# A change to a kernel

A Trainium2 kernel in Tile for eight cores. Each change is traced through the code before it is run; then its result is given, and at the end why.

## The inputs

From the reference program:

~~~python
kernel_name = 'mk_seq_preln_d1_jaxref_r4_83dd5b'
~~~

The reference program's inputs, by name, type and shape, before any split over the cores:

~~~text
L0_attn_hidden_states: bfloat16 [2, 1024, 512]
L0_attn_Wq: bfloat16 [512, 2048]
L0_attn_Wk: bfloat16 [512, 512]
L0_attn_Wv: bfloat16 [512, 512]
L0_attn_Wo: bfloat16 [2048, 512]
L0_attn_bo: bfloat16 [512]
L0_ffn_weight: bfloat16 [512, 512]
L0_ffn_scale: bfloat16 [512]
L0_ffn_expert_masks: bfloat16 [32, 512, 512]
L0_ffn_router_w: bfloat16 [32, 512]
~~~

## The kernel

This version passes the check below.

~~~python
import math
import numpy as np
import ml_dtypes
from concourse import bass, mybir
from concourse.masks import make_identity
BF = mybir.dt.bfloat16
F32 = mybir.dt.float32
F16 = mybir.dt.float16
U32 = mybir.dt.uint32
A = mybir.AluOpType
AF = mybir.ActivationFunctionType
AX = mybir.AxisListType
G8 = [list(range(8))]
T, D, H, DH, E, CAP = 1024, 512, 16, 128, 32, 32
EPS = 1e-5
BIG = 1500.0
def input_shard_spec():
    return {
        "L0_attn_Wq": (None, ("core_b", "hbm")),
        "L0_attn_Wk": (None, ("core_b", "hbm")),
        "L0_attn_Wv": (None, ("core_b", "hbm")),
        "L0_ffn_weight": ("hbm", None),
        "L0_ffn_scale": ("hbm",),
        "L0_ffn_expert_masks": (None, "hbm", None),
    }
def _split3(a):
    bf = ml_dtypes.bfloat16
    a = a.astype(np.float64)
    p = []
    for _ in range(3):
        v = a.astype(np.float32).astype(bf)
        p.append(v)
        a = a - v.astype(np.float64)
    return p
def _consts():
    bf = ml_dtypes.bfloat16
    inv = 1.0 / 10000.0 ** (np.arange(0, DH, 2, dtype=np.float32) / DH)
    fr = np.arange(T, dtype=np.float32)[:, None] * inv[None, :].astype(np.float32)
    fr = np.repeat(fr, 2, axis=-1).T
    cs = np.stack([np.cos(fr), np.sin(fr)], 1).astype(np.float16)
    pos = np.arange(T)
    lk = np.zeros((9, T), np.float32)
    for s in range(3):
        lk[2 * s] = (pos // 256) * 256
        lk[2 * s + 1] = pos % 256
        lk[6 + s] = 1.0
    rq = np.zeros((4, 9, 4, T), np.float32)
    for g in range(4):
        for h in range(4):
            sl = np.float32(2.0) ** np.float32(-(4 * g + h + 1) * 8.0 / H)
            sp = _split3(np.array([sl]))
            ap = _split3(-(float(sl) * pos))
            for s in range(3):
                rq[g, 2 * s, h] = np.float32(sp[s][0])
                rq[g, 2 * s + 1, h] = np.float32(sp[s][0])
                rq[g, 6 + s, h] = ap[s].astype(np.float32)
    rot = np.zeros((128, 128), np.float32)
    for k in range(64):
        rot[2 * k + 1, 2 * k] = -1.0
        rot[2 * k, 2 * k + 1] = 1.0
    tri = np.triu(np.ones((128, 128), np.float32), 1)
    mats = np.concatenate([rot, tri, np.ones((128, 128), np.float32)], 1)
    return cs, lk.astype(bf), rq.reshape(4, 9, 4 * T).astype(bf), mats.astype(bf)
def _segments(p):
    tiles, cur, base = [], [], 0
    q0 = 512 * p
    js = list(range(4 * p + 4))
    for a in range(0, len(js), 2):
        segs, off = [], 0
        for j in js[a:a + 2]:
            qlo = max(q0, 128 * j)
            n = q0 + 512 - qlo
            segs.append((j, qlo, n, off))
            off += n
        tiles.append((base, off, segs))
        base += off
    return tiles, base
def kernel(tc, ins, outs):
    nc = tc.nc
    x = ins["L0_attn_hidden_states"]
    out = outs[0]
    cs_np, lk_np, rq_np, mats_np = _consts()
    cs_d = nc.inline_tensor(cs_np, name="rope_cs")
    lk_d = nc.inline_tensor(lk_np, name="alibi_l")
    rq_d = nc.inline_tensor(rq_np, name="alibi_r")
    mats_d = nc.inline_tensor(mats_np, name="mats")
    pid = nc.partition_id()
    bidx = pid // 4
    gidx = pid % 4
    pair = (pid // 2) * 2
    half = pid % 2
    from contextlib import ExitStack
    with ExitStack() as es:
        const = es.enter_context(tc.sbuf_pool(name="const", bufs=1))
        work = es.enter_context(tc.sbuf_pool(name="work", bufs=2))
        ps = es.enter_context(tc.psum_pool(name="ps", bufs=2))
        xt4 = [work.tile([128, 4, 512], BF, name=f"xt{i}", tag=t, bufs=1) for i, t in ((0, "P"), (1, "PT"))]
        xt = [xt4[i // 4][:, i % 4, :] for i in range(8)]
        for i in range(8):
            nc.sync.dma_start(out=xt[i], in_=x[bass.ds(bidx, 1), 128 * i:128 * (i + 1), :].rearrange("b t d -> (b t) d"))
        wk = const.tile([128, 4, 128], BF, name="wk")
        nc.scalar.dma_start(out=wk[:], in_=ins["L0_attn_Wk"].rearrange("(k p) n -> p k n", p=128))
        wq = work.tile([128, 4, 512], BF, name="wq", tag="y", bufs=1)
        nc.scalar.dma_start(out=wq[:], in_=ins["L0_attn_Wq"].rearrange("(k p) n -> p k n", p=128))
        wv = const.tile([128, 4, 128], BF, name="wv")
        nc.scalar.dma_start(out=wv[:], in_=ins["L0_attn_Wv"].rearrange("(k p) n -> p k n", p=128))
        mats = const.tile([128, 384], BF, name="mats")
        nc.scalar.dma_start(out=mats[:], in_=mats_d[:, :])
        cs = const.tile([128, 2, T], F16, name="cs")
        nc.scalar.dma_start(out=cs[:], in_=cs_d[:, :, :])
        lk = const.tile([64, T], BF, name="lk")
        rq = const.tile([64, 4, T], BF, name="rq")
        for r in range(2):
            nc.sync.dma_start(out=lk[32 * r:32 * r + 9, :], in_=lk_d[:, :])
            nc.sync.dma_start(out=rq[32 * r:32 * r + 9, :, :].rearrange("k h t -> k (h t)"),
                              in_=rq_d[bass.ds(gidx, 1), :, :].rearrange("g k n -> (g k) n"))
        wgt = const.tile([128, 2, 512], BF, name="wgt")
        nc.sync.dma_start(out=wgt[:], in_=ins["L0_ffn_weight"].rearrange("(a p) i -> p a i", p=128))
        scl = const.tile([128, 2], BF, name="scl")
        with nc.allow_non_contiguous_dma("tiny"):
            nc.sync.dma_start(out=scl[:], in_=ins["L0_ffn_scale"].rearrange("(a p) -> p a", p=128))
        rw = const.tile([32, 512], BF, name="rw")
        nc.sync.dma_start(out=rw[:], in_=ins["L0_ffn_router_w"][:, :])
        bo = const.tile([128, 512], BF, name="bo")
        nc.sync.dma_start(out=bo[:], in_=ins["L0_attn_bo"][:].unsqueeze(0).to_broadcast([128, 512]))
        xo = [const.tile([128, 512], BF, name=f"xo{p}") for p in range(2)]
        for p in range(2):
            for b in range(2):
                nc.sync.dma_start(out=xo[p][64 * b:64 * b + 64, :],
                                  in_=x[b, bass.ds(pid * 64 + 512 * p, 64), :])
        wo = const.tile([128, 16, 512], BF, name="wo")
        nc.sync.dma_start(out=wo[:], in_=ins["L0_attn_Wo"].rearrange("(k p) n -> p k n", p=128))
        mt = ins["L0_ffn_expert_masks"].rearrange("e o i -> (e o) i")
        W = [[const.tile([128, 8, 256], BF, name=f"w{k}_{c}") for c in range(4)] for k in range(4)]
        for c in range(4):
            for k in range(4):
                nc.sync.dma_start_transpose(out=W[k][c][:].rearrange("p e o -> p (e o)").unsqueeze(1),
                                            in_=mt[2048 * c:2048 * (c + 1), 128 * k:128 * (k + 1)])
        idn = const.tile([128, 128], BF, name="idn")
        make_identity(nc, idn[:])
        idf = const.tile([128, 128], F32, name="idf")
        nc.gpsimd.tensor_copy(out=idf[:], in_=idn[:])
        idh = const.tile([128, 128], F16, name="idh")
        nc.gpsimd.tensor_copy(out=idh[:], in_=idn[:])
        iof = const.tile([128, E * CAP], F16, name="iof")
        nc.gpsimd.iota(iof[:], pattern=[[1, E * CAP]], base=0, channel_multiplier=0, allow_small_or_imprecise_dtypes=True)
        iop = const.tile([128, 8], F32, name="iop")
        nc.gpsimd.iota(iop[:], pattern=[[128, 8]], base=0, channel_multiplier=1, allow_small_or_imprecise_dtypes=True)
        ioe = const.tile([128, E], F32, name="ioe")
        nc.gpsimd.iota(ioe[:], pattern=[[1, E]], base=0, channel_multiplier=0, allow_small_or_imprecise_dtypes=True)
        nhalf = const.tile([128, 1], F32, name="nhalf")
        nc.gpsimd.memset(nhalf[:], -0.5)
        m30 = const.tile([128, 1], F32, name="m30")
        nc.gpsimd.memset(m30[:], -30.0)
        rot, tri, ones = mats[:, 0:128], mats[:, 128:256], mats[:, 256:384]
        def ln_stats(src, tag):
            st = work.tile([128, 6], F32, name="st", tag="st" + tag)
            nc.vector.bn_stats(out=st[:], in_=src)
            mv = work.tile([128, 2], F32, name="mv", tag="mv" + tag)
            nc.vector.bn_aggr(out=mv[:], in_=st[:])
            ve = work.tile([128, 2], F32, name="ve", tag="ve" + tag)
            nc.vector.tensor_scalar(out=ve[:, 0:1], in0=mv[:, 1:2], scalar1=EPS, scalar2=None, op0=A.add)
            nc.gpsimd.tensor_tensor(out=ve[:, 1:2], in0=ve[:, 0:1], in1=nhalf[:], op=A.pow)
            return mv, ve
        xT = [work.tile([128, 4, 512], BF, name=f"xT{c}", tag=f"hc{c}", bufs=1) for c in range(2)]
        for i in range(8):
            mv, ve = ln_stats(xt[i], "a")
            xn = work.tile([128, 512], BF, name="xn", tag="xn")
            nc.vector.tensor_scalar(out=xn[:], in0=xt[i], scalar1=mv[:, 0:1], scalar2=ve[:, 1:2], op0=A.subtract, op1=A.mult)
            pt = ps.tile([128, 4, 128], BF, name="pt", tag="m")
            for k in range(4):
                nc.tensor.transpose(pt[:, k, :], xn[:, 128 * k:128 * (k + 1)], idn[:])
            nc.vector.tensor_copy(out=xT[i // 4][:, :, 128 * (i % 4):128 * (i % 4 + 1)], in_=pt[:])
        qT = [[const.tile([128, 512], BF, name=f"qT{h}_{c}") for c in range(2)] for h in range(4)]
        kT = [const.tile([128, 512], BF, name=f"kT{c}") for c in range(2)]
        v1 = [const.tile([128, 130], BF, name=f"v1_{i}") for i in range(8)]
        def proj_rope(dst, w, c):
            s = ps.tile([128, 1024], F32, name="s", tag="s")
            for k in range(4):
                nc.tensor.matmul(s[:, 0:512], w[:, k, :], xT[c][:, k, :], start=(k == 0), stop=(k == 3))
            qb = work.tile([128, 512], BF, name="qb", tag="qb")
            nc.scalar.copy(out=qb[:], in_=s[:, 0:512])
            nc.tensor.matmul(s[:, 512:1024], rot, qb[:], start=True, stop=True)
            nc.vector.tensor_tensor(out=dst[:], in0=qb[:], in1=cs[:, 0, 512 * c:512 * (c + 1)], op=A.mult)
            t2 = work.tile([128, 512], BF, name="t2", tag="t2")
            nc.vector.tensor_tensor(out=t2[:], in0=s[:, 512:1024], in1=cs[:, 1, 512 * c:512 * (c + 1)], op=A.mult)
            nc.vector.tensor_tensor(out=dst[:], in0=dst[:], in1=t2[:], op=A.add)
        def vproj(c):
            for i in range(4):
                pv = ps.tile([128, 512], F32, name="pv", tag="m")
                for k in range(4):
                    nc.tensor.matmul(pv[:, 0:128], xT[c][:, k, 128 * i:128 * (i + 1)], wv[:, k, :], start=(k == 0), stop=(k == 3))
                nc.vector.tensor_copy(out=v1[4 * c + i][:, 0:128], in_=pv[:, 0:128])
                nc.gpsimd.memset(v1[4 * c + i][:, 128:129], 1.0)
        def attn_unit(p, h, mine):
            tiles, ncol = _segments(p)
            pT = work.tile([128, 3328], BF, name="pT", tag="pT")
            col = {}
            for ti, (base, n, segs) in enumerate(tiles):
                s = ps.tile([128, 1024], F32, name="s", tag="s")
                two = segs[1][3] == 512
                def alibi(si):
                    j, qlo, w_, off = segs[si]
                    r = 32 * si if two else 0
                    nc.tensor.matmul(s[:, off:off + w_], lk[r:r + 9, 128 * j:128 * (j + 1)], rq[r:r + 9, h, qlo:qlo + w_],
                                     start=True, stop=False)
                def qk(si):
                    j, qlo, w_, off = segs[si]
                    nc.tensor.matmul(s[:, off:off + w_], kT[j // 4][:, 128 * (j % 4):128 * (j % 4 + 1)],
                                     qT[h][p][:, qlo - 512 * p:qlo - 512 * p + w_], start=False, stop=True)
                if two:
                    alibi(0); alibi(1); qk(0); qk(1)
                else:
                    alibi(0); qk(0); alibi(1); qk(1)
                for j, qlo, w_, off in segs:
                    col[j] = (base + off, qlo)
                if ti % 2 == 0:
                    th = work.tile([128, 2048], F32, name="th", tag="th")
                    b0 = base
                nc.scalar.activation(out=th[:, base - b0:base - b0 + n], in_=s[:, 0:n], func=AF.Tanh, scale=1.0 / (30.0 * math.sqrt(DH)))
                if ti % 2 == 1:
                    nc.scalar.activation(out=pT[:, b0:base + n], in_=th[:, 0:base + n - b0], func=AF.Exp, scale=30.0, bias=m30[:])
                    for j, qlo, w_, off in tiles[ti - 1][2] + segs:
                        if qlo == 128 * j:
                            cb = col[j][0]
                            nc.gpsimd.affine_select(out=pT[:, cb:cb + 128], in_=pT[:, cb:cb + 128], pattern=[[1, 128]],
                                                    compare_op=A.is_ge, fill=0.0, base=0, channel_multiplier=-1)
            cx = ps.tile([128, 4, 256], F32, name="cx", tag="c", bufs=1)
            for qt in range(4):
                nj = 4 * p + qt + 1
                for j in range(nj):
                    cb, qlo = col[j]
                    o = cb + 512 * p + 128 * qt - qlo
                    nc.tensor.matmul(cx[:, qt, 0:129], pT[:, o:o + 128], v1[j][:, 0:129], start=(j == 0), stop=(j == nj - 1))
            rc = work.tile([128, 4, 1], F32, name="rc", tag="rc")
            nc.vector.reciprocal(out=rc[:], in_=cx[:, :, 128:129])
            cb_ = work.tile([128, 4, 128], BF, name="cbf", tag="cbf")
            nc.vector.tensor_tensor(out=cb_[:], in0=cx[:, :, 0:128], in1=rc[:].to_broadcast([128, 4, 128]), op=A.mult)
            pt = ps.tile([128, 4, 128], BF, name="pt2", tag="m")
            for qt in range(4):
                nc.tensor.transpose(pt[:, qt, :], cb_[:, qt, :], idn[:])
            nc.vector.tensor_copy(out=mine[:, :, 64 * h:64 * h + 64], in_=pt[:].rearrange("p a b -> p (a b)").rearrange("p (s t) -> p s t", t=64))
        wqT = const.tile([128, 4, 256], BF, name="wqT")
        def ffn_weights():
            pos = work.tile([128, 512], BF, name="pos", tag="xn")
            wn = wgt
            sc32 = work.tile([128, 2], F32, name="sc32", tag="sc32", bufs=1)
            nc.gpsimd.tensor_copy(out=sc32[:], in_=scl[:])
            for a in range(2):
                neg = work.tile([128, 512], BF, name="neg", tag="qb")
                nc.vector.tensor_scalar(out=pos[:], in0=wgt[:, a, :], scalar1=0.25, scalar2=sc32[:, a:a + 1], op0=A.is_gt, op1=A.mult)
                nc.vector.tensor_scalar(out=neg[:], in0=wgt[:, a, :], scalar1=-0.25, scalar2=sc32[:, a:a + 1], op0=A.is_lt, op1=A.mult)
                nc.vector.tensor_tensor(out=wn[:, a, :], in0=pos[:], in1=neg[:], op=A.subtract)
                pt = ps.tile([128, 4, 128], BF, name="pt3", tag="m")
                for k in range(4):
                    nc.tensor.transpose(pt[:, k, :], wn[:, a, 128 * k:128 * (k + 1)], idn[:])
                nc.vector.tensor_copy(out=wqT[:, :, 128 * a:128 * (a + 1)], in_=pt[:])
            i = 0
            for c in range(4):
                for k in range(4):
                    eng = nc.gpsimd if i % 8 in (1, 4, 6) else nc.vector
                    i += 1
                    eng.tensor_tensor(out=W[k][c][:], in0=W[k][c][:], in1=wqT[:, k, :].unsqueeze(1).to_broadcast([128, 8, 256]), op=A.mult)
        rwT = const.tile([128, 4, 32], F32, name="rwT")
        def router_weights():
            pt = ps.tile([128, 4, 128], BF, name="pt4", tag="m")
            for k in range(4):
                nc.tensor.transpose(pt[:, k, 0:32], rw[:, 128 * k:128 * (k + 1)], idn[0:32, 0:32])
            nc.vector.tensor_copy(out=rwT[:], in_=pt[:, :, 0:32])
        def post(p, every):
            px = ps.tile([128, 512], F32, name="px", tag="m")
            for r in range(4):
                for h in range(4):
                    for b in range(2):
                        nc.tensor.matmul(px[64 * b:64 * b + 64, :], every[:, 4 * b + r, 64 * h:64 * h + 64], wo[:, 4 * r + h, :],
                                         start=(r == 0 and h == 0), stop=(r == 3 and h == 3), tile_position=(0, 64 * b))
            xb = work.tile([128, 512], F32, name="xb", tag="xb", bufs=1)
            nc.gpsimd.tensor_tensor(out=xb[:], in0=xo[p][:], in1=bo[:], op=A.add)
            x1 = xb
            nc.vector.tensor_tensor(out=x1[:], in0=px[:], in1=xb[:], op=A.add)
            mv, ve = ln_stats(x1[:], "b")
            hf = x1
            nc.vector.tensor_scalar(out=hf[:], in0=x1[:], scalar1=mv[:, 0:1], scalar2=ve[:, 1:2], op0=A.subtract, op1=A.mult)
            hp = work.tile([128, 264], F32, name="hp", tag="hp")
            nc.scalar.copy(out=hp[:, 0:256].bitcast(BF), in_=hf[:])
            meta = hp[:, 256:260]
            ht = work.tile([128, 4, 128], F32, name="ht", tag="ht", bufs=1)
            pt = ps.tile([128, 4, 128], F32, name="pt5", tag="m")
            for k in range(4):
                nc.tensor.transpose(pt[:, k, :], hf[:, 128 * k:128 * (k + 1)], idf[:])
            nc.vector.tensor_copy(out=ht[:], in_=pt[:])
            pl = ps.tile([128, 512], F32, name="pl", tag="m")
            for k in range(4):
                nc.tensor.matmul(pl[:, 0:32], ht[:, k, :], rwT[:, k, :], start=(k == 0), stop=(k == 3))
            lg = work.tile([128, 32], F32, name="lg", tag="lg")
            nc.vector.tensor_copy(out=lg[:], in_=pl[:, 0:32])
            mx = work.tile([128, 8], F32, name="mx", tag="mx")
            ix = work.tile([128, 8], U32, name="ix", tag="ix")
            nc.vector.max_with_indices(out_max=mx[:], out_indices=ix[:], in_=lg[:])
            nm = work.tile([128, 1], F32, name="nm", tag="nm")
            nc.vector.tensor_scalar(out=nm[:], in0=mx[:, 0:1], scalar1=-1.0, scalar2=None, op0=A.mult)
            ex = work.tile([128, 32], F32, name="ex", tag="ex")
            sm = work.tile([128, 1], F32, name="sm", tag="sm")
            nc.scalar.activation(out=ex[:], in_=lg[:], func=AF.Exp, bias=nm[:], accum_out=sm[:])
            nc.vector.reciprocal(out=meta[:, 0:1], in_=sm[:])
            nc.vector.tensor_copy(out=meta[:, 1:2], in_=ix[:, 0:1])
            nc.vector.reciprocal(out=meta[:, 2:3], in_=ve[:, 1:2])
            nc.vector.tensor_copy(out=meta[:, 3:4], in_=mv[:, 0:1])
            nc.vector.memset(hp[:, 260:264], 0.0)
            return hp
        def moe(p, ev):
            pr = work.tile([128, 2, 264], F32, name="pr", tag="pr")
            nc.sync.dma_start(out=pr[:], in_=ev[bass.ds(pair, 2), :, :].rearrange("r p f -> p r f"))
            meta = [pr[:, j, 256:260] for j in range(2)]
            pr = [pr[:, j, 0:256].bitcast(BF) for j in range(2)]
            oh = work.tile([128, 2, 32], BF, name="oh", tag="oh")
            for j in range(2):
                nc.vector.tensor_scalar(out=oh[:, j, :], in0=ioe[:], scalar1=meta[j][:, 1:2], scalar2=None, op0=A.is_equal)
            pk = ps.tile([128, 512], F32, name="pk", tag="m")
            nc.tensor.matmul(pk[:, 0:32], tri, oh[:, 0, :], start=True, stop=True)
            nc.tensor.matmul(pk[:, 32:64], ones, oh[:, 0, :], start=True, stop=False)
            nc.tensor.matmul(pk[:, 32:64], tri, oh[:, 1, :], start=False, stop=True)
            rk = work.tile([128, 2], F32, name="rk", tag="rk")
            sc = work.tile([128, 2, 32], F32, name="scr", tag="scr")
            for j in range(2):
                nc.vector.tensor_tensor_reduce(out=sc[:, j, :], in0=pk[:, 32 * j:32 * j + 32], in1=oh[:, j, :], scale=1.0, scalar=0.0,
                                               op0=A.mult, op1=A.add, accum_out=rk[:, j:j + 1])
            return pr, meta, rk
        def moe_round(p, pr, meta, rk, base):
            sl = work.tile([128, 2], F32, name="sl", tag="sl")
            ov = work.tile([128, 2], F32, name="ov", tag="ov")
            P = work.tile([128, 2, E * CAP], BF, name="P", tag="P", bufs=1)
            slh = work.tile([128, 2], F16, name="slh", tag="slh")
            nc.vector.tensor_scalar(out=ov[:], in0=rk[:], scalar1=base + CAP - 0.5, scalar2=BIG, op0=A.is_gt, op1=A.mult)
            for j in range(2):
                nc.vector.tensor_scalar(out=sl[:, j:j + 1], in0=meta[j][:, 1:2], scalar1=float(CAP), scalar2=ov[:, j:j + 1], op0=A.mult, op1=A.add)
            nc.vector.tensor_tensor(out=slh[:], in0=sl[:], in1=rk[:], op=A.add)
            nc.vector.tensor_tensor(out=sl[:], in0=sl[:], in1=rk[:], op=A.add)
            for j in range(2):
                nc.vector.tensor_scalar(out=P[:, j, :], in0=iof[:], scalar1=sl[:, j:j + 1], scalar2=None, op0=A.is_equal)
            pb = ps.tile([128, 512], F32, name="pb", tag="m")
            for j in range(2):
                nc.tensor.matmul(pb[:, 128 * j:128 * (j + 1)], slh[:, j:j + 1].to_broadcast([128, 128]), idh[:], start=True, stop=True)
            sb = work.tile([128, 256], F16, name="sb", tag="sb")
            nc.vector.tensor_copy(out=sb[:], in_=pb[:, 0:256])
            PT = work.tile([128, 8, 256], BF, name="PT", tag="PT", bufs=1)
            for k in range(8):
                nc.vector.tensor_scalar(out=PT[:, k, :], in0=sb[:], scalar1=iop[:, k:k + 1], scalar2=None, op0=A.is_equal)
            hc2 = [work.tile([128, 2, E * CAP], BF, name="hc", tag=f"hc{c}", bufs=1) for c in range(2)]
            hc = [hc2[k // 2][:, k % 2, :] for k in range(4)]
            for k in range(4):
                for c in range(2):
                    pc = ps.tile([128, 512], F32, name="pc", tag="m")
                    for j in range(2):
                        nc.tensor.matmul(pc[:], pr[j][:, 128 * k:128 * (k + 1)], P[:, j, 512 * c:512 * (c + 1)], start=(j == 0), stop=(j == 1))
                    if (2 * k + c) % 2:
                        nc.vector.tensor_copy(out=hc[k][:, 512 * c:512 * (c + 1)], in_=pc[:])
                    else:
                        nc.scalar.copy(out=hc[k][:, 512 * c:512 * (c + 1)], in_=pc[:])
            y = work.tile([128, 8, 256], BF, name="y", tag="y", bufs=1)
            for g in range(8):
                py = ps.tile([128, 512], F32, name="py", tag="m")
                for k in range(4):
                    for j in range(4):
                        e = 4 * g + j
                        nc.tensor.matmul(py[32 * j:32 * j + 32, 0:256], hc[k][:, 32 * e:32 * e + 32], W[k][e // 8][:, e % 8, :],
                                         start=(k == 0), stop=(k == 3), tile_position=(0, 32 * j))
                if g % 2:
                    nc.vector.tensor_copy(out=y[:, g, :], in_=py[:, 0:256])
                else:
                    nc.scalar.copy(out=y[:, g, :], in_=py[:, 0:256])
            po = ps.tile([128, 2, 256], F32, name="po", tag="m")
            for j in range(2):
                for k in range(8):
                    nc.tensor.matmul(po[:, j, :], PT[:, k, 128 * j:128 * (j + 1)], y[:, k, :], start=(k == 0), stop=(k == 7))
            return po
        def finish(p, pr, meta, po):
            fin = work.tile([128, 2, 256], BF, name="fin", tag="fin")
            rs = work.tile([128, 2, 256], F32, name="rs", tag="rs", bufs=1)
            for j in range(2):
                nc.vector.tensor_scalar(out=rs[:, j, :], in0=pr[j][:, bass.ds(half * 256, 256)], scalar1=meta[j][:, 2:3], scalar2=meta[j][:, 3:4],
                                        op0=A.mult, op1=A.add)
                nc.vector.scalar_tensor_tensor(out=fin[:, j, :], in0=po[:, j, :], scalar=meta[j][:, 0:1], in1=rs[:, j, :], op0=A.mult, op1=A.add)
            return fin
        def exchange(dst, src, **kw):
            with tc.collective(replica_groups=G8, shared_outs=[dst[:]], sems=1) as cc:
                (recv,) = cc.sems
                inc = cc.remote_dma_broadcast_einops(dst[:], src[:], remote_sem=recv, **kw)
                cc.wait_inc(recv, inc, acquire=[dst[:]])
        def store(p, ev):
            for b in range(2):
                for hf in range(2):
                    for j in range(2):
                        dst = out[b, 512 * p:512 * p + 512, 256 * hf:256 * hf + 256].rearrange("(k j p) c -> j p k c", k=4, j=2)[j]
                        nc.sync.dma_start(out=dst, in_=ev[hf::2, 64 * b:64 * b + 64, 256 * j:256 * j + 256].rearrange("k p c -> p k c"))
        mine = [work.tile([128, 8, 256], BF, name=f"mine{p}", tag="mine", bufs=1) for p in range(1)] * 2
        every = [const.tile([128, 8, 256], BF, name=f"every{p}") for p in range(2)]
        ev2 = [nc.dram_tensor(f"ev2_{p}", [8, 128, 264], F32) for p in range(2)]
        ev3 = [nc.dram_tensor(f"ev3_{p}", [8, 128, 512], BF) for p in range(2)]
        proj_rope(kT[0], wk, 0)
        for h in range(4):
            proj_rope(qT[h][0], wq[:, :, 128 * h:128 * (h + 1)], 0)
        vproj(0)
        for h in range(4):
            attn_unit(0, h, mine[0])
        proj_rope(kT[1], wk, 1)
        for h in range(4):
            proj_rope(qT[h][1], wq[:, :, 128 * h:128 * (h + 1)], 1)
        vproj(1)
        exchange(every[0], mine[0], rearrange="R p S f -> S p R f")
        router_weights()
        ffn_weights()
        for h in range(4):
            attn_unit(1, h, mine[1])
        exchange(every[1], mine[1], rearrange="R p S f -> S p R f")
        for p in range(2):
            hp = post(p, every[p])
            exchange(ev2[p], hp, repeat="R p f -> S R p f")
            pr, meta, rk = moe(p, ev2[p])
            po = moe_round(p, pr, meta, rk, 0.0)
            fin = finish(p, pr, meta, po)
            exchange(ev3[p], fin[:].rearrange("p a b -> p (a b)"), repeat="R p f -> S R p f")
            store(p, ev3[p])
~~~

## The check

Each version is built for the chip and then run in the instruction-level simulator with its race detector on. The run must end, and the outputs must be finite and agree with the reference within bounds. A version can fail by a data race, a semaphore race, a deadlock, NaN or inf, wrong values, a read of memory that it has not written, or a refusal by the build. The simulator fills memory that was never written with NaN and refuses most reads of bytes that still belong to an earlier tile. Tile gives a tile its slot at its first write; tiles of one tag take their slots in the order in which the code first writes them, while other ready work may be reordered; a deadlock over slots is found when the kernel is built.

## Change 1, to the kernel above

~~~diff
--- before.py
+++ after.py
@@ -19,9 +19,9 @@
         "L0_attn_Wq": (None, ("core_b", "hbm")),
         "L0_attn_Wk": (None, ("core_b", "hbm")),
         "L0_attn_Wv": (None, ("core_b", "hbm")),
-        "L0_ffn_weight": ("hbm", None),
-        "L0_ffn_scale": ("hbm",),
-        "L0_ffn_expert_masks": (None, "hbm", None),
+        "L0_ffn_weight": (("core_b", "hbm"), None),
+        "L0_ffn_scale": (("core_b", "hbm"),),
+        "L0_ffn_expert_masks": (None, ("core_b", "hbm"), None),
     }
 def _split3(a):
     bf = ml_dtypes.bfloat16
@@ -87,8 +87,7 @@
     pid = nc.partition_id()
     bidx = pid // 4
     gidx = pid % 4
-    pair = (pid // 2) * 2
-    half = pid % 2
+    dom = (pid // 4) * 4
     from contextlib import ExitStack
     with ExitStack() as es:
         const = es.enter_context(tc.sbuf_pool(name="const", bufs=1))
@@ -96,46 +95,49 @@
         ps = es.enter_context(tc.psum_pool(name="ps", bufs=2))
         xt4 = [work.tile([128, 4, 512], BF, name=f"xt{i}", tag=t, bufs=1) for i, t in ((0, "P"), (1, "PT"))]
         xt = [xt4[i // 4][:, i % 4, :] for i in range(8)]
-        for i in range(8):
-            nc.sync.dma_start(out=xt[i], in_=x[bass.ds(bidx, 1), 128 * i:128 * (i + 1), :].rearrange("b t d -> (b t) d"))
         wk = const.tile([128, 4, 128], BF, name="wk")
-        nc.scalar.dma_start(out=wk[:], in_=ins["L0_attn_Wk"].rearrange("(k p) n -> p k n", p=128))
-        wq = work.tile([128, 4, 512], BF, name="wq", tag="y", bufs=1)
-        nc.scalar.dma_start(out=wq[:], in_=ins["L0_attn_Wq"].rearrange("(k p) n -> p k n", p=128))
+        wq = work.tile([128, 4, 512], BF, name="wq", tag="wq", bufs=1)
         wv = const.tile([128, 4, 128], BF, name="wv")
-        nc.scalar.dma_start(out=wv[:], in_=ins["L0_attn_Wv"].rearrange("(k p) n -> p k n", p=128))
         mats = const.tile([128, 384], BF, name="mats")
-        nc.scalar.dma_start(out=mats[:], in_=mats_d[:, :])
         cs = const.tile([128, 2, T], F16, name="cs")
-        nc.scalar.dma_start(out=cs[:], in_=cs_d[:, :, :])
         lk = const.tile([64, T], BF, name="lk")
         rq = const.tile([64, 4, T], BF, name="rq")
+        wgt = const.tile([128, 512], BF, name="wgt")
+        scl = const.tile([128, 1], BF, name="scl")
+        rw = const.tile([32, 512], BF, name="rw")
+        bo = const.tile([128, 512], BF, name="bo")
+        xo = [const.tile([128, 512], BF, name=f"xo{p}") for p in range(2)]
+        wo = const.tile([128, 16, 512], BF, name="wo")
+        W = [const.tile([128, E, 128], BF, name=f"w{k}") for k in range(4)]
+        def load_x(lo, hi):
+            for i in range(lo, hi):
+                nc.sync.dma_start(out=xt[i], in_=x[bass.ds(bidx, 1), 128 * i:128 * (i + 1), :].rearrange("b t d -> (b t) d"))
+        load_x(0, 4)
+        nc.scalar.dma_start(out=wk[:], in_=ins["L0_attn_Wk"].rearrange("(k p) n -> p k n", p=128))
+        nc.scalar.dma_start(out=mats[:], in_=mats_d[:, :])
+        nc.scalar.dma_start(out=wq[:], in_=ins["L0_attn_Wq"].rearrange("(k p) n -> p k n", p=128))
+        nc.scalar.dma_start(out=cs[:], in_=cs_d[:, :, :])
+        nc.scalar.dma_start(out=wv[:], in_=ins["L0_attn_Wv"].rearrange("(k p) n -> p k n", p=128))
         for r in range(2):
             nc.sync.dma_start(out=lk[32 * r:32 * r + 9, :], in_=lk_d[:, :])
             nc.sync.dma_start(out=rq[32 * r:32 * r + 9, :, :].rearrange("k h t -> k (h t)"),
                               in_=rq_d[bass.ds(gidx, 1), :, :].rearrange("g k n -> (g k) n"))
-        wgt = const.tile([128, 2, 512], BF, name="wgt")
-        nc.sync.dma_start(out=wgt[:], in_=ins["L0_ffn_weight"].rearrange("(a p) i -> p a i", p=128))
-        scl = const.tile([128, 2], BF, name="scl")
+        load_x(4, 8)
+        nc.sync.dma_start(out=wgt[:], in_=ins["L0_ffn_weight"][:, :])
         with nc.allow_non_contiguous_dma("tiny"):
-            nc.sync.dma_start(out=scl[:], in_=ins["L0_ffn_scale"].rearrange("(a p) -> p a", p=128))
-        rw = const.tile([32, 512], BF, name="rw")
+            nc.sync.dma_start(out=scl[:], in_=ins["L0_ffn_scale"].rearrange("(p a) -> p a", a=1))
+        mt = ins["L0_ffn_expert_masks"].rearrange("e o i -> (e o) i")
+        for k in range(4):
+            for c in range(2):
+                nc.sync.dma_start_transpose(out=W[k][:].rearrange("p e o -> p (e o)")[:, 2048 * c:2048 * (c + 1)].unsqueeze(1),
+                                            in_=mt[2048 * c:2048 * (c + 1), 128 * k:128 * (k + 1)])
         nc.sync.dma_start(out=rw[:], in_=ins["L0_ffn_router_w"][:, :])
-        bo = const.tile([128, 512], BF, name="bo")
         nc.sync.dma_start(out=bo[:], in_=ins["L0_attn_bo"][:].unsqueeze(0).to_broadcast([128, 512]))
-        xo = [const.tile([128, 512], BF, name=f"xo{p}") for p in range(2)]
         for p in range(2):
             for b in range(2):
                 nc.sync.dma_start(out=xo[p][64 * b:64 * b + 64, :],
                                   in_=x[b, bass.ds(pid * 64 + 512 * p, 64), :])
-        wo = const.tile([128, 16, 512], BF, name="wo")
         nc.sync.dma_start(out=wo[:], in_=ins["L0_attn_Wo"].rearrange("(k p) n -> p k n", p=128))
-        mt = ins["L0_ffn_expert_masks"].rearrange("e o i -> (e o) i")
-        W = [[const.tile([128, 8, 256], BF, name=f"w{k}_{c}") for c in range(4)] for k in range(4)]
-        for c in range(4):
-            for k in range(4):
-                nc.sync.dma_start_transpose(out=W[k][c][:].rearrange("p e o -> p (e o)").unsqueeze(1),
-                                            in_=mt[2048 * c:2048 * (c + 1), 128 * k:128 * (k + 1)])
         idn = const.tile([128, 128], BF, name="idn")
         make_identity(nc, idn[:])
         idf = const.tile([128, 128], F32, name="idf")
@@ -240,27 +242,22 @@
             for qt in range(4):
                 nc.tensor.transpose(pt[:, qt, :], cb_[:, qt, :], idn[:])
             nc.vector.tensor_copy(out=mine[:, :, 64 * h:64 * h + 64], in_=pt[:].rearrange("p a b -> p (a b)").rearrange("p (s t) -> p s t", t=64))
-        wqT = const.tile([128, 4, 256], BF, name="wqT")
+        wqT = const.tile([128, 4, 128], BF, name="wqT")
         def ffn_weights():
             pos = work.tile([128, 512], BF, name="pos", tag="xn")
-            wn = wgt
-            sc32 = work.tile([128, 2], F32, name="sc32", tag="sc32", bufs=1)
+            sc32 = work.tile([128, 1], F32, name="sc32", tag="sc32", bufs=1)
             nc.gpsimd.tensor_copy(out=sc32[:], in_=scl[:])
-            for a in range(2):
-                neg = work.tile([128, 512], BF, name="neg", tag="qb")
-                nc.vector.tensor_scalar(out=pos[:], in0=wgt[:, a, :], scalar1=0.25, scalar2=sc32[:, a:a + 1], op0=A.is_gt, op1=A.mult)
-                nc.vector.tensor_scalar(out=neg[:], in0=wgt[:, a, :], scalar1=-0.25, scalar2=sc32[:, a:a + 1], op0=A.is_lt, op1=A.mult)
-                nc.vector.tensor_tensor(out=wn[:, a, :], in0=pos[:], in1=neg[:], op=A.subtract)
-                pt = ps.tile([128, 4, 128], BF, name="pt3", tag="m")
-                for k in range(4):
-                    nc.tensor.transpose(pt[:, k, :], wn[:, a, 128 * k:128 * (k + 1)], idn[:])
-                nc.vector.tensor_copy(out=wqT[:, :, 128 * a:128 * (a + 1)], in_=pt[:])
-            i = 0
-            for c in range(4):
-                for k in range(4):
-                    eng = nc.gpsimd if i % 8 in (1, 4, 6) else nc.vector
-                    i += 1
-                    eng.tensor_tensor(out=W[k][c][:], in0=W[k][c][:], in1=wqT[:, k, :].unsqueeze(1).to_broadcast([128, 8, 256]), op=A.mult)
+            neg = work.tile([128, 512], BF, name="neg", tag="qb")
+            nc.vector.tensor_scalar(out=pos[:], in0=wgt[:], scalar1=0.25, scalar2=sc32[:], op0=A.is_gt, op1=A.mult)
+            nc.vector.tensor_scalar(out=neg[:], in0=wgt[:], scalar1=-0.25, scalar2=sc32[:], op0=A.is_lt, op1=A.mult)
+            nc.vector.tensor_tensor(out=wgt[:], in0=pos[:], in1=neg[:], op=A.subtract)
+            pt = ps.tile([128, 4, 128], BF, name="pt3", tag="m")
+            for k in range(4):
+                nc.tensor.transpose(pt[:, k, :], wgt[:, 128 * k:128 * (k + 1)], idn[:])
+            nc.vector.tensor_copy(out=wqT[:], in_=pt[:])
+        def ffn_mask(k, c):
+            nc.vector.tensor_tensor(out=W[k][:, 8 * c:8 * c + 8, :], in0=W[k][:, 8 * c:8 * c + 8, :],
+                                    in1=wqT[:, k, :].unsqueeze(1).to_broadcast([128, 8, 128]), op=A.mult)
         rwT = const.tile([128, 4, 32], F32, name="rwT")
         def router_weights():
             pt = ps.tile([128, 4, 128], BF, name="pt4", tag="m")
@@ -309,76 +306,78 @@
             nc.vector.memset(hp[:, 260:264], 0.0)
             return hp
         def moe(p, ev):
-            pr = work.tile([128, 2, 264], F32, name="pr", tag="pr")
-            nc.sync.dma_start(out=pr[:], in_=ev[bass.ds(pair, 2), :, :].rearrange("r p f -> p r f"))
-            meta = [pr[:, j, 256:260] for j in range(2)]
-            pr = [pr[:, j, 0:256].bitcast(BF) for j in range(2)]
-            oh = work.tile([128, 2, 32], BF, name="oh", tag="oh")
-            for j in range(2):
+            pr = work.tile([128, 4, 264], F32, name="pr", tag="pr", bufs=1)
+            nc.gpsimd.tensor_copy(out=pr[:, :, 256:264], in_=ev[:, bass.ds(dom, 4), 256:264])
+            nc.vector.tensor_copy(out=pr[:, :, 0:256], in_=ev[:, bass.ds(dom, 4), 0:256])
+            meta = [pr[:, j, 256:260] for j in range(4)]
+            hb = [pr[:, j, 0:256].bitcast(BF) for j in range(4)]
+            oh = work.tile([128, 4, 32], BF, name="oh", tag="oh")
+            for j in range(4):
                 nc.vector.tensor_scalar(out=oh[:, j, :], in0=ioe[:], scalar1=meta[j][:, 1:2], scalar2=None, op0=A.is_equal)
             pk = ps.tile([128, 512], F32, name="pk", tag="m")
-            nc.tensor.matmul(pk[:, 0:32], tri, oh[:, 0, :], start=True, stop=True)
-            nc.tensor.matmul(pk[:, 32:64], ones, oh[:, 0, :], start=True, stop=False)
-            nc.tensor.matmul(pk[:, 32:64], tri, oh[:, 1, :], start=False, stop=True)
-            rk = work.tile([128, 2], F32, name="rk", tag="rk")
-            sc = work.tile([128, 2, 32], F32, name="scr", tag="scr")
-            for j in range(2):
-                nc.vector.tensor_tensor_reduce(out=sc[:, j, :], in0=pk[:, 32 * j:32 * j + 32], in1=oh[:, j, :], scale=1.0, scalar=0.0,
-                                               op0=A.mult, op1=A.add, accum_out=rk[:, j:j + 1])
-            return pr, meta, rk
-        def moe_round(p, pr, meta, rk, base):
-            sl = work.tile([128, 2], F32, name="sl", tag="sl")
-            ov = work.tile([128, 2], F32, name="ov", tag="ov")
-            P = work.tile([128, 2, E * CAP], BF, name="P", tag="P", bufs=1)
-            slh = work.tile([128, 2], F16, name="slh", tag="slh")
+            for j in range(4):
+                for i in range(j):
+                    nc.tensor.matmul(pk[:, 32 * j:32 * j + 32], ones, oh[:, i, :], start=(i == 0), stop=False)
+                nc.tensor.matmul(pk[:, 32 * j:32 * j + 32], tri, oh[:, j, :], start=(j == 0), stop=True)
+            rk = work.tile([128, 4], F32, name="rk", tag="rk")
+            sc = work.tile([128, 4, 32], F32, name="scr", tag="scr")
+            nc.vector.tensor_tensor(out=sc[:], in0=pk[:, 0:128].rearrange("p (j e) -> p j e", j=4), in1=oh[:], op=A.mult)
+            nc.vector.tensor_reduce(out=rk[:], in_=sc[:], axis=AX.X, op=A.add)
+            return pr, hb, meta, rk
+        def moe_round(p, pr, hb, meta, rk, base):
+            sl = work.tile([128, 4], F32, name="sl", tag="sl")
+            ov = work.tile([128, 4], F32, name="ov", tag="ov")
+            P = work.tile([128, 4, E * CAP], BF, name="P", tag="P", bufs=1)
+            slh = work.tile([128, 4], F16, name="slh", tag="slh")
             nc.vector.tensor_scalar(out=ov[:], in0=rk[:], scalar1=base + CAP - 0.5, scalar2=BIG, op0=A.is_gt, op1=A.mult)
-            for j in range(2):
-                nc.vector.tensor_scalar(out=sl[:, j:j + 1], in0=meta[j][:, 1:2], scalar1=float(CAP), scalar2=ov[:, j:j + 1], op0=A.mult, op1=A.add)
-            nc.vector.tensor_tensor(out=slh[:], in0=sl[:], in1=rk[:], op=A.add)
-            nc.vector.tensor_tensor(out=sl[:], in0=sl[:], in1=rk[:], op=A.add)
-            for j in range(2):
+            nc.vector.tensor_tensor(out=ov[:], in0=ov[:], in1=rk[:], op=A.add)
+            nc.vector.scalar_tensor_tensor(out=sl[:], in0=pr[:, :, 257], scalar=float(CAP), in1=ov[:], op0=A.mult, op1=A.add)
+            nc.vector.tensor_copy(out=slh[:], in_=sl[:])
+            for j in range(4):
                 nc.vector.tensor_scalar(out=P[:, j, :], in0=iof[:], scalar1=sl[:, j:j + 1], scalar2=None, op0=A.is_equal)
             pb = ps.tile([128, 512], F32, name="pb", tag="m")
-            for j in range(2):
+            for j in range(4):
                 nc.tensor.matmul(pb[:, 128 * j:128 * (j + 1)], slh[:, j:j + 1].to_broadcast([128, 128]), idh[:], start=True, stop=True)
-            sb = work.tile([128, 256], F16, name="sb", tag="sb")
-            nc.vector.tensor_copy(out=sb[:], in_=pb[:, 0:256])
-            PT = work.tile([128, 8, 256], BF, name="PT", tag="PT", bufs=1)
+            sb = work.tile([128, 512], F16, name="sb", tag="sb", bufs=1)
+            nc.scalar.copy(out=sb[:], in_=pb[:])
+            PT = work.tile([128, 8, 512], BF, name="PT", tag="PT", bufs=1)
             for k in range(8):
                 nc.vector.tensor_scalar(out=PT[:, k, :], in0=sb[:], scalar1=iop[:, k:k + 1], scalar2=None, op0=A.is_equal)
             hc2 = [work.tile([128, 2, E * CAP], BF, name="hc", tag=f"hc{c}", bufs=1) for c in range(2)]
             hc = [hc2[k // 2][:, k % 2, :] for k in range(4)]
             for k in range(4):
+                pc = ps.tile([128, 1024], F32, name="pc", tag="s")
                 for c in range(2):
-                    pc = ps.tile([128, 512], F32, name="pc", tag="m")
-                    for j in range(2):
-                        nc.tensor.matmul(pc[:], pr[j][:, 128 * k:128 * (k + 1)], P[:, j, 512 * c:512 * (c + 1)], start=(j == 0), stop=(j == 1))
-                    if (2 * k + c) % 2:
-                        nc.vector.tensor_copy(out=hc[k][:, 512 * c:512 * (c + 1)], in_=pc[:])
-                    else:
-                        nc.scalar.copy(out=hc[k][:, 512 * c:512 * (c + 1)], in_=pc[:])
-            y = work.tile([128, 8, 256], BF, name="y", tag="y", bufs=1)
-            for g in range(8):
-                py = ps.tile([128, 512], F32, name="py", tag="m")
-                for k in range(4):
                     for j in range(4):
-                        e = 4 * g + j
-                        nc.tensor.matmul(py[32 * j:32 * j + 32, 0:256], hc[k][:, 32 * e:32 * e + 32], W[k][e // 8][:, e % 8, :],
-                                         start=(k == 0), stop=(k == 3), tile_position=(0, 32 * j))
+                        nc.tensor.matmul(pc[:, 512 * c:512 * (c + 1)], hb[j][:, 128 * k:128 * (k + 1)], P[:, j, 512 * c:512 * (c + 1)],
+                                         start=(j == 0), stop=(j == 3))
+                if k % 2:
+                    nc.vector.tensor_copy(out=hc[k], in_=pc[:])
+                else:
+                    nc.scalar.copy(out=hc[k], in_=pc[:])
+            y = work.tile([128, 8, 128], BF, name="y", tag="y", bufs=1)
+            for g in range(2):
+                py = ps.tile([128, 4, 128], F32, name="py", tag="m")
+                for q in range(4):
+                    for k in range(4):
+                        for j in range(4):
+                            e = 16 * g + 4 * q + j
+                            nc.tensor.matmul(py[32 * j:32 * j + 32, q, :], hc[k][:, 32 * e:32 * e + 32], W[k][:, e, :],
+                                             start=(k == 0), stop=(k == 3), tile_position=(0, 32 * j))
                 if g % 2:
-                    nc.vector.tensor_copy(out=y[:, g, :], in_=py[:, 0:256])
+                    nc.vector.tensor_copy(out=y[:, 4 * g:4 * g + 4, :], in_=py[:])
                 else:
-                    nc.scalar.copy(out=y[:, g, :], in_=py[:, 0:256])
-            po = ps.tile([128, 2, 256], F32, name="po", tag="m")
-            for j in range(2):
+                    nc.scalar.copy(out=y[:, 4 * g:4 * g + 4, :], in_=py[:])
+            po = ps.tile([128, 4, 128], F32, name="po", tag="m")
+            for j in range(4):
                 for k in range(8):
                     nc.tensor.matmul(po[:, j, :], PT[:, k, 128 * j:128 * (j + 1)], y[:, k, :], start=(k == 0), stop=(k == 7))
             return po
-        def finish(p, pr, meta, po):
-            fin = work.tile([128, 2, 256], BF, name="fin", tag="fin")
-            rs = work.tile([128, 2, 256], F32, name="rs", tag="rs", bufs=1)
-            for j in range(2):
-                nc.vector.tensor_scalar(out=rs[:, j, :], in0=pr[j][:, bass.ds(half * 256, 256)], scalar1=meta[j][:, 2:3], scalar2=meta[j][:, 3:4],
+        def finish(p, hb, meta, po):
+            fin = work.tile([128, 4, 128], BF, name="fin", tag="fin")
+            rs = work.tile([128, 4, 128], F32, name="rs", tag="rs", bufs=1)
+            for j in range(4):
+                nc.vector.tensor_scalar(out=rs[:, j, :], in0=hb[j][:, bass.ds(gidx * 128, 128)], scalar1=meta[j][:, 2:3], scalar2=meta[j][:, 3:4],
                                         op0=A.mult, op1=A.add)
                 nc.vector.scalar_tensor_tensor(out=fin[:, j, :], in0=po[:, j, :], scalar=meta[j][:, 0:1], in1=rs[:, j, :], op0=A.mult, op1=A.add)
             return fin
@@ -389,35 +388,48 @@
                 cc.wait_inc(recv, inc, acquire=[dst[:]])
         def store(p, ev):
             for b in range(2):
-                for hf in range(2):
-                    for j in range(2):
-                        dst = out[b, 512 * p:512 * p + 512, 256 * hf:256 * hf + 256].rearrange("(k j p) c -> j p k c", k=4, j=2)[j]
-                        nc.sync.dma_start(out=dst, in_=ev[hf::2, 64 * b:64 * b + 64, 256 * j:256 * j + 256].rearrange("k p c -> p k c"))
-        mine = [work.tile([128, 8, 256], BF, name=f"mine{p}", tag="mine", bufs=1) for p in range(1)] * 2
+                for d in range(2):
+                    r0 = 512 * p + 256 * d
+                    (nc.sync if d else nc.scalar).dma_start(out=out[b, r0:r0 + 256, :].rearrange("(j t) c -> t j c", t=64),
+                                      in_=ev[64 * b:64 * b + 64, :, 4 * d:4 * d + 4, :].rearrange("t j q c -> t j (q c)"))
+        mine = [const.tile([128, 8, 256], BF, name=f"mine{p}") for p in range(2)]
         every = [const.tile([128, 8, 256], BF, name=f"every{p}") for p in range(2)]
-        ev2 = [nc.dram_tensor(f"ev2_{p}", [8, 128, 264], F32) for p in range(2)]
-        ev3 = [nc.dram_tensor(f"ev3_{p}", [8, 128, 512], BF) for p in range(2)]
+        ev2 = [const.tile([128, 8, 264], F32, name=f"ev2_{p}") for p in range(2)]
+        ev3 = [const.tile([128, 4, 8, 128], BF, name=f"ev3_{p}") for p in range(2)]
+        def tail_a(p):
+            hp = post(p, every[p])
+            exchange(ev2[p], hp, repeat="R p f -> S p R f")
+        def tail_b(p):
+            pr, hb, meta, rk = moe(p, ev2[p])
+            po = moe_round(p, pr, hb, meta, rk, 0.0)
+            fin = finish(p, hb, meta, po)
+            exchange(ev3[p], fin[:].rearrange("p a b -> p (a b)"), repeat="R p (j c) -> S p j R c", sizes={"j": 4, "c": 128})
+            store(p, ev3[p])
         proj_rope(kT[0], wk, 0)
         for h in range(4):
             proj_rope(qT[h][0], wq[:, :, 128 * h:128 * (h + 1)], 0)
         vproj(0)
         for h in range(4):
             attn_unit(0, h, mine[0])
+        exchange(every[0], mine[0], rearrange="R p S f -> S p R f")
         proj_rope(kT[1], wk, 1)
         for h in range(4):
             proj_rope(qT[h][1], wq[:, :, 128 * h:128 * (h + 1)], 1)
         vproj(1)
-        exchange(every[0], mine[0], rearrange="R p S f -> S p R f")
         router_weights()
         ffn_weights()
-        for h in range(4):
-            attn_unit(1, h, mine[1])
+        attn_unit(1, 0, mine[1])
+        for k in range(4):
+            ffn_mask(k, 0)
+            ffn_mask(k, 1)
+        attn_unit(1, 1, mine[1])
+        for k in range(4):
+            ffn_mask(k, 2)
+            ffn_mask(k, 3)
+        attn_unit(1, 2, mine[1])
+        attn_unit(1, 3, mine[1])
         exchange(every[1], mine[1], rearrange="R p S f -> S p R f")
-        for p in range(2):
-            hp = post(p, every[p])
-            exchange(ev2[p], hp, repeat="R p f -> S R p f")
-            pr, meta, rk = moe(p, ev2[p])
-            po = moe_round(p, pr, meta, rk, 0.0)
-            fin = finish(p, pr, meta, po)
-            exchange(ev3[p], fin[:].rearrange("p a b -> p (a b)"), repeat="R p f -> S R p f")
-            store(p, ev3[p])
+        tail_a(0)
+        tail_b(0)
+        tail_a(1)
+        tail_b(1)
~~~

### Trace

1. The diff in order.
 - Shard specs for the FFN weight, scale and masks move from "hbm" to ("core_b", "hbm").
 - `pair` and `half` go; `dom = (pid // 4) * 4` comes in.
 - `wq` leaves tag "y" for its own tag "wq". The loads are reordered around `load_x`. `wgt` becomes [128,512], `scl` [128,1], and `W` four tiles [128,32,128].
 - `wqT` halves, and the mask multiply becomes `ffn_mask(k, c)` on VectorE.
 - `moe` reads four blocks out of SBUF `ev2`. `pr` is [128,4,264] with bufs=1, and `oh`, `scr`, `P`, `PT`, `sb` double their width; `sb` drops to one buffer.
 - `pc` moves to PSUM tag "s"; `py` and `po` are [128,4,128].
 - `finish` and `store` use 128-column pieces.
 - `mine` becomes two const tiles. `ev2` and `ev3` move from DRAM to const SBUF tiles.
 - The end of the kernel is regrouped as `tail_a` and `tail_b`.

2. Shards and shapes. Four cores hold 128 output rows each, so `wgt` is [128,512] and `scl` is [128,1]. The flattened masks have 32*128 = 4096 rows; c = 0 takes rows 0..2047 and c = 1 takes 2048..4095, which together fill `W[k]` exactly. All the transposes are issued from sync, one stream. The shapes agree.

3. Masking. `ffn_mask(k, c)` covers experts 8c..8c+7 with c = 0..3, so all 32 are multiplied once. `wqT` is written in `ffn_weights` before the first call. No unmasked expert remains.

4. Token blocks. `post` gives core r the tokens 64r + 512p of both batches. `dom` is 0 or 4, so `ev[:, bass.ds(dom, 4), ...]` stays inside 8 entries. `repeat="R p f -> S p R f"` puts the sender on dim 1, matching the tile [128,8,264]. The GpSimd copy writes columns 256..263 and the VectorE copy 0..255, so all of `pr` is written. All operands lie in SBUF.

5. Ranks. For j = 0 a single `tri` matmul has start and stop set. For j = 3 the `ones` matmuls i = 0, 1, 2 start at i = 0, then `tri` stops. Groups in the one bank run one after another, each in its own 32 columns, so a later start clears bits only of finished sums. The sum over `oh` gives the rank among 512 tokens, with CAP still 32. Could an expert now overflow? Even loading gives 16 per expert, against 8 in the 256-token version; actual router counts are not printed, so this stays a lesser risk.

6. PSUM. Tag "m" is 2 KiB by 2, two banks. Tag "s" is 4 KiB by 2, four banks; `pc` [128,1024] F32 fits it, and each matmul covers one bank. Tag "c" is [128,4,256] F32 = 4 KiB, two banks. The total stays 8. In `py`, for q = 0 the k loop completes before q = 1 starts, and the four j write different quadrants, so no open sum is cleared.

7. Output. Sender R places its piece at `ev3[:, j, R, :]`. For d = 1, `4 * d:4 * d + 4` picks senders 4..7, whose blocks j are tokens 256 + 64j, and q times 128 gives the columns. `store` writes rows 512p + 256 + 64j + t. That agrees.

8. Does SBUF still hold it all? The Trainium skill's SBUF page gives 224 KiB per partition, about 208 KiB (212992 bytes) once the descriptor scratch is reserved. The const pool, with 32-byte padding:
 - wk+wv 2048, mats 768, cs 4096, lk 2048, rq 8192: 17152.
 - wgt 1024, scl 32, rw 1024, bo 1024, xo 2048, wo 16384, W 4*8192 = 32768: running 71456.
 - idn+idf+idh 1024, iof 2048, iop 32, ioe 128, nhalf and m30 64: 74752.
 - qT 8192, kT 2048, v1 8*288 = 2304, wqT 1024, rwT 512: 88832.
 - mine 8192, every 8192: 105216.
 - ev2 2*8*264*4 = 16896, ev3 2*4*8*128*2 = 16384: 138496.

9. The work pool has two buffers unless a tag says otherwise.
 - P 8192, PT 8192, wq 4096, y 2048, hc0+hc1 8192: 30720.
 - xn, qb, t2, cbf at 2048 each: 38912. pT 2*6656 = 13312: 52224. th 2*8192 = 16384: 68608.
 - xb 2048, ht 2048, hp 2*1056 = 2112: 74816.
 - pr 4224, oh 512, scr 1024, sb 1024, fin 2048, rs 2048: 85696.
 - lg 256, ex 256, and the small st, mv, ve, rc, mx, ix, nm, sm, rk, sl, ov, slh, sc32 at 32-byte slots, near 1000: about 87200.
 The sum is about 225700 bytes, some 12700 above 212992.

10. Does the passing code agree with that limit? Going back: W +32768, wgt and wqT +2048, mine −4096 net, ev2 and ev3 −33280, P and PT −8192, wq and y sharing −2048, oh and scr −768. That is −13568, hence about 212100 bytes, just below 212992. The limit and the passing total are consistent, with under 1 KiB spare there. The growth of 13568 bytes far exceeds that margin.

11. Can lifetimes rescue it? `const` and `work` are both entered through the same ExitStack and stay open to the end, and each tag keeps its own slots. `ev2` and `ev3` have distinct names, hence distinct tags with one slot each. Nothing returns space between phases. Only a limit nearer the full 229376 bytes would admit the tiles.

12. Weighing. Index maps, PSUM banks and accumulation groups hold as traced. A changed overflow count over 512 tokens is a possible value fault. The space excess does not depend on schedule and would be met at allocation, ahead of any run. The forecast is that the build refuses the kernel for lack of SBUF; the doubt is whether the 16 KiB scratch is really withheld.

Verdict before the run: the build refuses it (chance of passing: 17 in 100).

### Result

The version was refused by the build.

~~~text
ValueError: Not enough space for pool "work" with 85.15625 kb per partition, max_allocated=0 in MemoryType.SB. There was 72.59375 kb per partition left
Pool allocated at kernel.py:108
~~~

## Trying a fix

Steps 8 to 11 found it: pool "work" wants 85.15625 kb (87200 bytes), with 72.59375 kb left. A repair must free 12.5625 kb. `P`, `PT` and `xt4` never live beside `th`, so tag "th" can carry them, saving 16 kb without removing a buffer from attention.

~~~diff
--- before.py
+++ after.py
@@ -94,5 +94,5 @@
         work = es.enter_context(tc.sbuf_pool(name="work", bufs=2))
         ps = es.enter_context(tc.psum_pool(name="ps", bufs=2))
-        xt4 = [work.tile([128, 4, 512], BF, name=f"xt{i}", tag=t, bufs=1) for i, t in ((0, "P"), (1, "PT"))]
+        xt4 = [work.tile([128, 4, 512], BF, name=f"xt{i}", tag="th") for i in range(2)]
         xt = [xt4[i // 4][:, i % 4, :] for i in range(8)]
         wk = const.tile([128, 4, 128], BF, name="wk")
@@ -328,5 +328,5 @@
             sl = work.tile([128, 4], F32, name="sl", tag="sl")
             ov = work.tile([128, 4], F32, name="ov", tag="ov")
-            P = work.tile([128, 4, E * CAP], BF, name="P", tag="P", bufs=1)
+            P = work.tile([128, 4, E * CAP], BF, name="P", tag="th")
             slh = work.tile([128, 4], F16, name="slh", tag="slh")
             nc.vector.tensor_scalar(out=ov[:], in0=rk[:], scalar1=base + CAP - 0.5, scalar2=BIG, op0=A.is_gt, op1=A.mult)
@@ -341,5 +341,5 @@
             sb = work.tile([128, 512], F16, name="sb", tag="sb", bufs=1)
             nc.scalar.copy(out=sb[:], in_=pb[:])
-            PT = work.tile([128, 8, 512], BF, name="PT", tag="PT", bufs=1)
+            PT = work.tile([128, 8, 512], BF, name="PT", tag="th")
             for k in range(8):
                 nc.vector.tensor_scalar(out=PT[:, k, :], in0=sb[:], scalar1=iop[:, k:k + 1], scalar2=None, op0=A.is_equal)
~~~

Tag "th" already owns two slots of 8192 bytes, the size of `P` and `PT`. Dropping the two other tags leaves 69.15625 kb, below 72.59375. First writes run `xt4`, then every `th`, then `P` and `PT`, each waiting only for earlier readers, so no cycle over slots is expected. The hidden risks are an expert with more than 32 of 512 tokens, and the new SBUF exchanges, neither of which has yet run. Chance of passing: 77 in 100.

The patched version passed the check.

The run confirms that the tiles now fit and that the router counts and new SBUF exchanges meet the check's bounds; it was not run on a chip. The patch cures the fault for the check. For `xt4`, "never live beside `th`" holds only in code order: with separate tags, a `th` tile of `attn_unit(0, h, mine[0])` could have been written while `xt[4]` to `xt[7]` were still to be read. For `P` and `PT` it holds in any order, since they depend on `px`, which is first written in tag "m" after `pt2` of the last attention unit, and that `pt2` needs every `th` tile of its unit. Returning `wq` to tag "y" would save only 2048 bytes.

## Why change 1 failed

The rule, that a whole pool must fit at once in what remains of the partition, comes from the message; the Trainium skill's SBUF page gives the rough size, about 208 KiB.

Before the change, `ev2` and `ev3` lay in DRAM, both entries of `mine` were one tile, `wq` shared tag "y", and `P`, `PT`, `oh` and `scr` were half as wide. These kept the total about 700 bytes within the limit that the message implies.

On a chip. The build refuses this version, so no program exists and nothing reaches a chip.

The trace in hindsight. The forecast was right, by the real cause. Steps 8 and 9 decided it, and their totals hold. The message implies a limit 160 bytes below the round 212992 once the const total of 138496 is taken off, so the shortage is 12864 bytes where the trace has "some 12700". The result settles the doubt in step 12: the scratch is withheld. Step 5 left the overflow count over 512 tokens open. The patched version keeps the same `CAP` and four blocks and passes, so that suspicion fails for the tested inputs.

To carry over. When a change moves DRAM buffers into SBUF, widens tiles or splits shared tags, add up in bytes every const tile and, for every work tag, its largest tile times its buffers, since one large saving such as the halved `W` may not cover the additions.
